# A change to a kernel

A Trainium2 kernel in raw Bass. Each change is traced through the code before it is run; then its result is given, and at the end why.

## The inputs

From the reference program:

~~~python
kernel_name = 'mk_seq_postln_d1_jaxref_r8_44db34'
~~~

The reference program's inputs, by name, type and shape:

~~~text
L0_attn_hidden_states: float32 [2, 1024, 512]
L0_attn_up_w: float32 [128, 512]
L0_attn_gate_w: float32 [128, 512]
L0_attn_local_point: float32 [128]
L0_attn_local_approx_output: float32 [512, 128]
L0_attn_fuse_weight: float32 [512, 128, 6]
L0_attn_discount_factor: float32 [6]
L0_attn_ffn_gate_w: float32 [1248, 512]
L0_attn_ffn_up_w: float32 [1248, 512]
L0_attn_ffn_down_w: float32 [512, 1248]
L0_ffn_c1_w: float32 [16, 512]
L0_ffn_c2_w: float32 [1792, 16]
L0_ffn_w1: float32 [1792, 512]
L0_ffn_w2t: float32 [1792, 512]
~~~

## The kernel

This version passes the check below. Parts that the changes do not touch are left out, as marked.

~~~python
from contextlib import ExitStack, contextmanager
import concourse.bass as bass
from concourse import mybir
F32 = mybir.dt.float32
F16 = mybir.dt.float16
BF16 = mybir.dt.bfloat16
I32 = mybir.dt.int32
U8 = mybir.dt.uint8
ALU = mybir.AluOpType
ACT = mybir.ActivationFunctionType
AX = mybir.AxisListType
P = 128
TOKENS, H, S, G = 2048, 512, 128, 6
F1, F2, RANK, SPARSITY = 1248, 1792, 16, 32
THD, EPS = 2.5, 1e-5
KC = H // P
GT = 512
GROUPS = TOKENS // GT
TPG = GT // P
# ... lines 20 to 35 left out
TERMS = G + 1
RING = 3
XT_AT = W2_AT
FUSE_AT = XT_AT + 2 * KC * GT
UG_AT = FUSE_AT + (TERMS + 1) * H
TERM_AT = UG_AT + KC * 2 * S
UNUSED_AT = TERM_AT + TERMS * GT
assert UNUSED_AT + TPG * H <= W1_AT - W1_SLOT
TOP = 13
# ... lines 45 to 52 stand in the diff
        self.engine, self.sem, self.base, self.n = engine, sem, 0, 0
    def did(self, instruction):
        instruction.then_inc(self.sem, 1)
        self.n += 1
    def settle(self):
        self.engine.wait_ge(self.sem, self.base + self.n)
# ... lines 59 to 66 left out
def program(nc, x, x_t, ug_t, point, discount, fuse_t, w1_all, c1_rep, c2_rep, w2_all, consts, out):
    ctx = ExitStack()
    with ctx:
        def sb(name, shape, dt):
            return ctx.enter_context(nc.sbuf_tensor(name, shape, dt))
        def sem(name):
            return ctx.enter_context(nc.semaphore(name))
# ... lines 74 to 76 left out
        xs = sb("xs", [P, GROUPS * 2 * KC * GT], F16)
        work = sb("work", [P, 2 * 3072], F16)
        work32 = work[:, :].bitcast(F32)
        c2_stack = sb("c2_stack", [P, F2], BF16)
        c1_parts = sb("c1_parts", [P, 2 * KC * P], F16)
# ... lines 82 to 85 left out
        point_sb = sb("point_sb", [P, 1], F32)
        disc_sb = sb("disc_sb", [P, G], F32)
# ... lines 88 to 91 left out
        ident32 = const_sb[:, 4 + SPARSITY:4 + SPARSITY + P]
        x_part, peak = sc[:, 0:4], sc[:, 5:8]
        w2_part_max = sc[:, 0:5]
        w_part = sc[:, 8:12]
        x_exp, x_scale, x_inv = sc[:, 16:20], sc[:, 20:24], sc[:, 24:28]
# ... lines 97 to 100 left out
        factor = sc[:, 53:53 + G]
        c1_part, c1_spare, c1_exp, c1_scale, c1_inv = [sc[:, i:i + 1] for i in range(59, 64)]
# ... lines 103 to 105 left out
        t_part = small[:, 0:4]
        t_exp, t_scale, t_inv, t_in = small[:, 8:12], small[:, 12:16], small[:, 16:20], small[:, 20:24]
        f_part, f_max, f_exp, f_scale, f_inv = small[:, 24:27], small[:, 27:28], small[:, 28:29], small[:, 29:30], small[:, 30:31]
        fuse_scale = small[:, 31:31 + TERMS]
        u_max, d_max, d_two, k_two, factor_max, silu_first = [small[:, i:i + 1] for i in range(38, 44)]
        def words(at, n):
            return big32[:, at:at + n]
        xt = [words(XT_AT + i * KC * GT, KC * GT) for i in range(2)]
        fuse_raw = [words(FUSE_AT + (m + 1) * H, H) for m in range(TERMS)]
        ug = words(UG_AT, KC * 2 * S)
        def fuse_part(m, part):
            at = 2 * (FUSE_AT + m * H) + part * H
            return big16[:, at:at + H]
        def term_part(m, part, a=0, n=GT):
            at = 2 * (TERM_AT + m * GT) + part * GT + a
# ... lines 121 to 127 stand in the diff
            at = 2 * W1_AT + k * 2 * H + part * H
            return lambda a, n: big16[:, bass.ds(s * (2 * W1_SLOT) + (at + a), n)]
        def w2_part(c, k, part):
            at = 2 * W2_AT + k * 2 * H + part * H
            return lambda a, n: big16[:, bass.ds(c * (2 * W2_SLOT) + (at + a), n)]
        def x_part16(g, part, kc, a=0, n=GT):
            return xs[:, bass.ds(g * (2 * KC * GT) + ((part * KC + kc) * GT + a), n)]
        act32 = [work32[:, j * GT:(j + 1) * GT] for j in range(2)]
        def act_part(pair, j, part, a=0, n=GT):
            return work[:, bass.ds((pair % 2) * (4 * GT) + (4 * GT + (2 * j + part) * GT + a), n)]
        def spare_x(g, a, n):
            return xs[:, g * 2 * KC * GT + a:g * 2 * KC * GT + a + n]
        c2_raw = spare_x(GROUPS - 2, 0, 2 * F2).bitcast(F32)
        c1_raw = spare_x(GROUPS - 1, 0, 2 * KC * P).bitcast(F32)
        c2_round = spare_x(GROUPS - 1, 2 * KC * P, F2).bitcast(BF16)
# ... lines 143 to 155 left out
        mask = big16[:, mask_at:mask_at + TPG * 2 * P].bitcast(BF16)
        def bank(name):
            return ctx.enter_context(nc.psum_tensor(name, [P, 512], F32))
        pa, pb, pick_a, pick_b = bank("pa"), bank("pb"), bank("pick_a"), bank("pick_b")
        acc = [bank(f"acc{t}") for t in range(TPG)]
# ... lines 161 to 175 stand in the diff
        factor_ready, fuse_hi, u_copied, xhi_ready = sem("factor_ready"), sem("fuse_hi"), sem("u_copied"), sem("xhi_ready")
        term_hi, c2_cast = sem("term_hi"), sem("c2_cast")
        point_negated = sem("point_negated")
        sum_copied, rows_started = sem("sum_copied"), sem("rows_started")
        silu_ready, act_hi = sem("silu_ready"), sem("act_hi")
        w1_hi, w2_hi = sem("w1_hi"), sem("w2_hi")
        x1_hi, x1t_copied, c1_hi = sem("x1_hi"), sem("x1t_copied"), sem("c1_hi")
        act_lo, peak_ready, term_lo = sem("act_lo"), sem("peak_ready"), sem("term_lo")
        fuse_lo = sem("fuse_lo")
        vstep = sem("vstep")
        delta_ready, terms_ready, banks_added = sem("delta_ready"), sem("terms_ready"), sem("banks_added")
        term_scaled, fuse_scaled, c2_rest = sem("term_scaled"), sem("fuse_scaled"), sem("c2_rest")
        max_part, x_scaled, w_scaled, xlo_ready = sem("max_part"), sem("x_scaled"), sem("w_scaled"), sem("xlo_ready")
        w1_lo, w2_lo, swiglu_ready = sem("w1_lo"), sem("w2_lo"), sem("swiglu_ready")
        x1_ready, x1_lo, z_stacked, score_used = sem("x1_ready"), sem("x1_lo"), sem("z_stacked"), sem("score_used")
        c1_scaled, c1_lo = sem("c1_scaled"), sem("c1_lo")
        f_scaled, t_scaled = sem("f_scaled"), sem("t_scaled")
        c2_stacked, mask_ready, rows_out = sem("c2_stacked"), sem("mask_ready"), sem("rows_out")
# ... lines 194 to 201 left out
        act_passed, vector_passed, tensor_passed = sem("act_passed"), sem("vector_passed"), sem("tensor_passed")
        FUSE_LOADS = ((0, 3), (3, 6), (6, TERMS))
        def u_bank(g):
            return (pa, pick_a)[g % 2]
        def delta_bank(g):
            return (pb, pick_b)[g % 2]
        def apart(engine, passed):
            engine.sem_inc(passed, 1)
        block = ctx.enter_context(nc.Block())
# ... lines 211 to 221 stand in the diff
            for dst, src in ((point_sb[:, :], point), (disc_sb[:, :], discount)):
                sp.dma_start(dst, src).then_inc(vectors_in, 16)
# ... lines 224 to 231 stand in the diff
            half = C1 // 2 * W1_SLOT
            def load_w1(i):
                sp.dma_start(w1_raw[:, i * half:(i + 1) * half], w1_all[:, i * half:(i + 1) * half]).then_inc(w1_in[i], 16)
            load_w1(0)
            for g in (2, 3):
                sp.wait_ge(delta_pre_ready, g - 1)
                sp.wait_ge(xlo_ready, g - 1)
                load_xt(g)
# ... lines 240 to 242 left out
            sp.wait_ge(rows_started, GROUPS * TPG)
            for i, (c0, c1) in enumerate(W2_PIECES):
                if c0 == 0:
                    sp.wait_ge(xlo_ready, GROUPS)
                if c1 == C2:
                    sp.wait_ge(w1_lo, 3 * C1)
                sp.dma_start(w2_raw[:, c0 * W2_SLOT:c1 * W2_SLOT], w2_all[:, c0 * W2_SLOT:c1 * W2_SLOT]).then_inc(w2_in[i], 16)
            for g in range(GROUPS - 1):
                sp.wait_ge(rows_out, TPG * (g + 1))
                sp.dma_start(out[g * GT:(g + 1) * GT, :].rearrange("(t p) m -> p t m", p=P),
                             rows[:, g * TPG:(g + 1) * TPG, :]).then_inc(out_done, 16)
            for t in range(TPG):
                tile = (GROUPS - 1) * TPG + t
                sp.wait_ge(rows_out, tile + 1)
                sp.dma_start(out[tile * P:(tile + 1) * P, :], rows[:, tile, :]).then_inc(out_done, 16)
            sp.wait_ge(out_done, 16 * (GROUPS - 1 + TPG))
        @block.tensor
        def _(pe):
            def split_product(dst, weights, g, stop=True):
                apart(pe, tensor_passed)
                for kc in range(KC):
                    for wp, xp in ((0, 0), (0, 1), (1, 0)):
                        mm = nc.tensor.matmul(dst[:, :], weights(wp)(kc * P, P), x_part16(g, xp, kc),
                                              start=(kc == 0 and wp == xp), stop=(stop and kc == KC - 1 and wp == 1))
                return mm
            def second_product(pair, j, weights, first, last, done=None, free=None):
                for t in range(TPG):
                    if free is not None:
                        pe.wait_ge(banks_added, free(t))
                    if t == 0 or free is not None:
                        apart(pe, tensor_passed)
                    for ap, wp in ((0, 0), (0, 1), (1, 0)):
                        mm = nc.tensor.matmul(acc[t][:, :], act_part(pair, j, ap, t * P, P), weights(wp)(0, H),
                                              start=(first and ap == wp), stop=(last and ap == 1))
                    if done is not None:
                        mm.then_inc(done, 1)
            ug_v = ug.rearrange("p (k s) -> p k s", k=KC)
            def peaks(i, parts, dst):
                pe.wait_ge(max_part, PEAK_PARTS[i])
                if i == 0:
                    pe.wait_ge(const_in, 16)
# ... lines 284 to 311 stand in the diff
                    if g == 0:
                        pe.wait_ge(fuse_lo, m + 1)
                    for t in range(TPG):
                        if m == 0 and g:
                            pe.wait_ge(sum_copied, (g - 1) * TPG + t + 1)
                        for tp, fp in ((0, 0), (0, 1), (1, 0)):
                            mm = nc.tensor.matmul(acc[t][:, :], term_part(m, tp, t * P, P), fuse_part(m, fp),
                                                  start=(m == 0 and tp == fp), stop=(m == G and tp == 1))
                        if m == G:
# ... lines 321 to 330 stand in the diff
                    up_and_delta(g + 1)
                taylor(g)
            def transposes(tile, dst, free):
                pe.wait_ge(x1_lo, tile + 1)
                pe.wait_ge(score_used, free)
                for part in range(2):
                    for kc in range(KC):
                        mm = nc.tensor.transpose(dst[:, :].bitcast(F16)[:, part * H + kc * P:part * H + (kc + 1) * P],
                                                 x1_part[part][:, kc * P:(kc + 1) * P], ident16[:, :])
                mm.then_inc(x1t_ready, 1)
            def z_product(tile, g, t, dst, free):
                pe.wait_ge(score_used, free)
                pe.wait_ge(x1t_copied, tile + 1)
                for kc in range(KC):
                    for wp, xp in ((0, 0), (0, 1), (1, 0)):
                        mm = nc.tensor.matmul(dst[:, 0:P], c1_parts[:, (wp * KC + kc) * P:(wp * KC + kc + 1) * P],
                                              x_part16(g, xp, kc, t * P, P),
                                              start=(kc == 0 and wp == xp), stop=(kc == KC - 1 and wp == 1))
                mm.then_inc(z_ready, 1)
            def scores(tile, k, dst):
                pe.wait_ge(z_stacked, tile + 1)
                nc.tensor.matmul(dst[:, 0:PICK_COLS], z_stack, c2_stack[:, k * PICK_COLS:(k + 1) * PICK_COLS],
                                 start=True, stop=True).then_inc(score_ready, 1)
            def unit1(g, u, tile=None, start=False, converted=False, after_gate=None):
                for j in range(2):
# ... lines 356 to 361 left out
                    split_product(pa, lambda part: w1_part(s, 0, part), g).then_inc(gate_ready, 1)
# ... lines 363 to 372 left out
                    split_product(pb, lambda part: w1_part(s, 1, part), g).then_inc(up_ready, 1)
                    if tile is not None:
                        if j == 1:
                            pe.wait_ge(score_used, tile * PICKS + (PICKS + 2))
                        scores(tile, 2 * j + 1, pick_b)
            def down(g, u, kind, tile=None):
                before = g * U1 + u - 1
                for j in range(2):
# ... lines 381 to 384 left out
                    second_product(before, j, lambda part: w1_part(slot, 2, part), first, last,
                                   done=down_ready if last else None,
                                   free=(lambda t: added(1, g - 1, t)) if first else None)
                    if tile is not None:
                        if j == 0:
                            transposes(tile, pick_a, tile * PICKS + 3)
                        else:
                            z_product(tile, g - 1, u - 1, pick_b, tile * PICKS + 4)
# ... lines 393 to 401 left out
            pe.wait_ge(u_copied, GROUPS)
            pe.wait_ge(delta_ready, GROUPS)
            for u in range(U1):
                unit1(0, u, start=(u == 0), converted=True,
                      after_gate=(lambda: peaks(PEAK_W2, [w_part[:, 2:3]], pick_b)) if u == U1 - 1 else None)
# ... lines 407 to 421 left out
            def second2(g, u, kind, after_first):
                before = g * U2 + u - 1
                for j in range(2):
# ... lines 425 to 427 left out
                    second_product(before + GROUPS * U1, j, lambda part: w2_part(c, 1, part), first, last,
# ... lines 429 to 432 left out
            def hidden(dst, c, g, unit, j):
                apart(pe, tensor_passed)
                split_product(dst, lambda part: w2_part(c, 0, part), g, stop=False)
                if j == 0:
                    pe.wait_ge(mask_ready, unit + 1)
                for t in range(TPG):
                    mm = nc.tensor.matmul(dst[:, t * P:(t + 1) * P], mask[:, (t * 2 + j) * P:(t * 2 + j + 1) * P],
                                          lower16, start=False, stop=(t == TPG - 1))
                mm.then_inc(hid_ready, 1)
            def unit2(g, u, after_first, after_hidden, after_third, kind, start=False, by_tile=False):
                for j, dst in enumerate((pa, pb)):
# ... lines 444 to 446 left out
                    hidden(dst, u * 2 + j, g, g * U2 + u, j)
                    (after_first, after_hidden)[j]()
                if kind == "phase 1":
                    before = GROUPS * U1 - 1
                    for j in range(2):
                        pe.wait_ge(act_lo, before * 2 + j + 1)
                        second_product(before, j, lambda part: w1_part(1 - j, 2, part), False, j == 1,
# ... lines 454 to 474 left out
            def z2(tile):
                return lambda: z_product(tile, GROUPS - 1, tile - (GROUPS - 1) * TPG, pick_b, tile * PICKS + 4)
# ... lines 477 to 498 left out
            for t in range(TPG):
                for j in range(2):
                    for ap, wp in ((0, 0), (0, 1), (1, 0)):
                        mm = nc.tensor.matmul(acc[t][:, :], act_part(before + GROUPS * U1, j, ap, t * P, P),
                                              w2_part(C2 - 2 + j, 1, wp)(0, H), start=False, stop=(j == 1 and ap == 1))
                mm.then_inc(sparse_ready, 1)
        @block.scalar
        def _(act):
            act.wait_ge(vectors_in, 16 * 2)
# ... lines 508 to 511 left out
                act.activation(fuse_part(m, 0), fuse_raw[m], ACT.Copy, scale=fuse_scale[:, m:m + 1]).then_inc(fuse_hi, 1)
            def x_hi(g, i):
                act.wait_ge(x_scaled, g + 1)
                act.activation(xs[:, bass.ds(g * (2 * KC * GT), KC * GT)], xt[i], ACT.Copy,
                               scale=x_scale[:, bass.ds(g, 1)]).then_inc(xhi_ready, 1)
            def make_delta(g):
                act.wait_ge(delta_pre_ready, g + 1)
                if g == 0:
# ... lines 520 to 526 stand in the diff
                    if g:
                        act.wait_ge(rows_started, (g - 1) * TPG + t + 1)
                    act.activation(taylor_sum[t], acc[t][:, :], ACT.Copy, scale=t_inv[:, g:g + 1]).then_inc(sum_copied, 1)
            def terms_high(g):
                act.wait_ge(u_ready, g + 1)
                act.wait_ge(term_scaled, g + 1)
                if g:
                    act.wait_ge(term_lo, g * TERMS + 1 - RING)
                act.activation(term[g * TERMS % RING], u_bank(g)[:, :], ACT.Copy, scale=t_in[:, g:g + 1]).then_inc(u_copied, 1)
                for m in range(TERMS):
                    n = g * TERMS + m
                    if m:
                        act.wait_ge(terms_ready, g * G + m)
                    else:
                        act.wait_ge(u_copied, g + 1)
                    if g and m < G:
                        act.wait_ge(term_used, (g - 1) * G + m + 1)
                    elif g:
                        act.wait_ge(taylor_ready, g * TPG)
# ... lines 546 to 551 stand in the diff
                        act.wait_ge(c2_rest, 1)
                        act.activation(c2_round, c2_raw, ACT.Copy).then_inc(c2_cast, 1)
                    if g == 3 and m == 2:
                        copy_sums(2)
                    if g == 3 and m == 4:
                        act.wait_ge(c2_stacked, 1)
                        x_hi(2, 0)
                    if g == 3 and m == 5:
                        x_hi(3, 1)
# ... lines 561 to 565 left out
                            act.wait_ge(w1_lo, 3 * (d - 1) + k + 1)
                        act.activation(w1_part(s, k, 0)(0, H), w1_raw[:, s * W1_SLOT + k * H:s * W1_SLOT + (k + 1) * H],
                                       ACT.Copy, scale=w_scale[:, 0:1]).then_inc(w1_hi, 1)
            make_delta(0)
            act.wait_ge(fuse_scaled, 1)
# ... lines 571 to 577 stand in the diff
            act.wait_ge(c1_scaled, 1)
            act.activation(c1_parts[:, 0:KC * P], c1_raw, ACT.Copy, scale=c1_scale).then_inc(c1_hi, 1)
            act.wait_ge(c2_in, 16)
            act.activation(c2_round, c2_raw, ACT.Copy).then_inc(c2_cast, 1)
            copy_sums(1)
# ... lines 583 to 614 left out
            def x1t_copy(g, t, src):
                act.wait_ge(x1t_ready, g * TPG + (t + 1))
                apart(act, act_passed)
                dst = xs[:, bass.ds(g * (2 * KC * GT), 2 * KC * GT)].rearrange("p (k t) -> p k t", k=2 * KC)
                act.activation(dst[:, :, bass.ds(t * P, P)], src[:, :].bitcast(F16).rearrange("p (k t) -> p k t", k=2 * KC),
# ... lines 620 to 628 left out
            def prepare(u):
                def go(at, j):
                    if at == 0:
                        if (u, j) in W1_BEFORE_UP:
                            w1_high(*W1_BEFORE_UP[u, j])
                    elif (u, j) in W1_AFTER_UP:
                        w1_high(*W1_AFTER_UP[u, j])
                    elif (u, j) == (0, 1):
                        copy_sums(3)
                    if u == U1 - 1:
                        prepare_w2(2 * j + at)
# ... lines 640 to 644 left out
            swiglu(1, 0, slots=lambda at, j: prepare_w2(4 + 2 * j + at))
# ... lines 646 to 652 left out
            def hidden(g, u, high=None, copy=None):
                for j in range(2):
# ... lines 655 to 658 left out
                    act.activation(act32[j], (pa, pb)[j][:, :], ACT.Relu, scale=HID_SCALE)
                    act.activation(act_part(GROUPS * U1 + g * U2 + u, j, 0), (pa, pb)[j][:, :], ACT.Relu,
# ... lines 661 to 678 left out
        def _(pool):
# ... lines 680 to 682 left out
            def terms_low(g):
                for m in range(TERMS):
                    n = g * TERMS + m
                    pool.wait_ge(term_hi, n + 1)
                    nc.gpsimd.tensor_tensor(term_part(m, 1), term[n % RING], term_part(m, 0), ALU.subtract).then_inc(term_lo, 1)
# ... lines 688 to 704 left out
        def _(dve):
            v = nc.vector
            steps = Steps(dve, vstep)
            step, settle = steps.did, steps.settle
# ... lines 709 to 711 left out
            def power_scales(m, e, s, inv, signal):
                m, e, s, inv = (a.bitcast(I32) for a in (m, e, s, inv))
                step(v.tensor_scalar(e, m, 0x7F800000, None, ALU.bitwise_and))
                settle()
                step(v.tensor_scalar(e, e, float((127 - 40) << 23), float((127 + 40) << 23), ALU.max, ALU.min))
                settle()
                step(v.tensor_scalar(inv, e, float(-(TOP << 23)), None, ALU.add))
                v.tensor_scalar(s, e, -1.0, float((254 + TOP) << 23), ALU.mult, ALU.add).then_inc(signal, 1)
            def take_tile(tile, t, scalar):
                r = rows[:, bass.ds(tile, 1), :].rearrange("p a m -> p (a m)")
                v.scalar_tensor_tensor(out=r, in0=acc[t][:, :], scalar=scalar, in1=r,
                                       op0=ALU.mult, op1=ALU.add).then_inc(banks_added, 1)
            def peaks(i, n, src):
                dve.wait_ge(peak_ready, i + 1)
                step(v.tensor_reduce(peak[:, 0:n], src[:, 0:n * P].rearrange("p (n k) -> p n k", n=n), axis=AX.X, op=ALU.max))
                settle()
            def small_constants():
                dve.wait_ge(const_in, 16)
                step(v.tensor_copy(ident16[:, :], ident32))
                step(v.tensor_copy(rev16[:, :], rev32))
            def rest_c2():
                dve.wait_ge(c2_cast, 1)
                v.scalar_tensor_tensor(out=c2_raw, in0=c2_round, scalar=c2_later, in1=c2_raw,
                                       op0=ALU.mult, op1=ALU.add).then_inc(c2_rest, 1)
            def stack_c2():
                dve.wait_ge(c2_cast, 2)
                v.scalar_tensor_tensor(out=c2_stack[:, :], in0=c2_round, scalar=c2_last, in1=c2_raw,
                                       op0=ALU.mult, op1=ALU.add).then_inc(c2_stacked, 1)
            def w1_max(i):
                dve.wait_ge(w1_in[i // 3], 16)
                at = (i // 3 * 5 + i % 3 * 2) * W1_SLOT
                n = (1 if i % 3 == 2 else 2) * W1_SLOT
                step(v.tensor_reduce(w1_part_max[:, i:i + 1], w1_raw[:, at:at + n], axis=AX.X, op=ALU.max,
                                     apply_absolute_value=True))
            def w1_low(d0, d1):
                for d in range(d0, d1):
                    s = C1 - 1 - d
                    for k in range(3):
                        dve.wait_ge(w1_hi, 3 * d + k + 1)
                        v.scalar_tensor_tensor(out=w1_part(s, k, 1)(0, H), in0=w1_raw[:, s * W1_SLOT + k * H:s * W1_SLOT + (k + 1) * H],
# ... lines 752 to 758 stand in the diff
                dve.wait_ge(x_scaled, GROUPS)
                settle()
                step(v.tensor_scalar(gate_out, x_inv, w_inv[:, 0:1], None, ALU.mult))
                step(v.tensor_scalar(up_out, x_scale, w_scale[:, 0:1], 2.0 ** -59, ALU.mult, ALU.mult))
                settle()
                step(v.scalar_tensor_tensor(out=spare, in0=gate_out, scalar=2.0 ** 59, in1=gate_out, op0=ALU.mult, op1=ALU.mult))
                settle()
                step(v.tensor_scalar(down_out, spare, w_inv[:, 0:1], None, ALU.mult))
                settle()
            def fuse_max(i):
                m0, m1 = FUSE_LOADS[i]
                dve.wait_ge(fuse_in[i], 16)
                step(v.tensor_reduce(f_part[:, i:i + 1], words(FUSE_AT + (m0 + 1) * H, (m1 - m0) * H), axis=AX.X, op=ALU.max,
                                     apply_absolute_value=True))
            def scale_fuse():
                dve.wait_ge(factor_ready, 1)
                step(v.tensor_reduce(factor_max, factor, axis=AX.X, op=ALU.max))
                settle()
                step(v.tensor_reduce(f_max, f_part, axis=AX.X, op=ALU.max))
                settle()
                step(v.scalar_tensor_tensor(out=f_max, in0=factor_max, scalar=1.0, in1=f_max, op0=ALU.max, op1=ALU.mult))
                settle()
                power_scales(f_max, f_exp, f_scale, f_inv, f_scaled)
                dve.wait_ge(f_scaled, 1)
# ... lines 783 to 793 stand in the diff
                dve.wait_ge(u_ready, g + 1)
                step(v.tensor_reduce(u_max, u_bank(g)[:, :], axis=AX.X, op=ALU.max, apply_absolute_value=True))
# ... lines 796 to 802 stand in the diff
                step(v.tensor_tensor(d_two, d_max, d_max, ALU.mult))
                settle()
                step(v.tensor_tensor(k_two, k_two, k_two, ALU.mult))
                step(v.tensor_tensor(d_two, d_two, d_two, ALU.mult))
                settle()
                step(v.scalar_tensor_tensor(out=d_two, in0=d_two, scalar=1.0, in1=k_two, op0=ALU.max, op1=ALU.mult))
                settle()
# ... lines 810 to 821 stand in the diff
                for m in range(1, TERMS):
                    n = g * TERMS + m
                    if m == 1:
                        dve.wait_ge(u_copied, g + 1)
                    else:
                        dve.wait_ge(terms_ready, g * G + m - 1)
# ... lines 828 to 835 stand in the diff
                    else:
                        between_terms(g, m)
            def fuse_low(m):
                dve.wait_ge(fuse_hi, m + 1)
                v.scalar_tensor_tensor(out=fuse_part(m, 1), in0=fuse_raw[m], scalar=fuse_scale[:, m:m + 1], in1=fuse_part(m, 0),
                                       op0=ALU.mult, op1=ALU.subtract).then_inc(fuse_lo, 1)
            def between_terms(g, m):
# ... lines 843 to 850 stand in the diff
                    rest_c2()
                elif g == 2 and m == 4:
                    w1_max(2)
                elif g == 3 and m == 2:
                    stack_c2()
                elif g == 3 and m in (3, 4, 5):
                    w1_max(m)
            def x_low(g):
                dve.wait_ge(xhi_ready, g + 1)
                lo = xs[:, ((g * 2 + 1) * KC) * GT:((g * 2 + 2) * KC) * GT]
                hi = xs[:, (g * 2 * KC) * GT:((g * 2 + 1) * KC) * GT]
# ... lines 862 to 880 stand in the diff
                if g == 0:
# ... lines 882 to 899 stand in the diff
            scale_phase1_sums()
            w1_low(0, W1_BEFORE)
            def swiglu(g, u, j):
                n = g * C1 + u * 2 + j
                dve.wait_ge(up_ready, n + 1)
                dve.wait_ge(silu_ready, n + 1)
                v.scalar_tensor_tensor(out=act32[j], in0=pb[:, :], scalar=up_out[:, bass.ds(g, 1)], in1=act32[j],
                                       op0=ALU.mult, op1=ALU.mult).then_inc(swiglu_ready, 1)
# ... lines 908 to 913 left out
            def moments(g, phase, tiles=range(TPG)):
# ... lines 915 to 918 left out
                settle()
# ... lines 920 to 922 left out
            def normalise(g, signal, tiles=range(TPG)):
                at = slice(tiles[0], tiles[-1] + 1)
                ve_, y_, ya_ = ve[:, at], y[:, at], ya[:, at]
                settle()
                step(v.tensor_scalar(ve_, mv[:, at, 1], EPS, None, ALU.add))
                settle()
                step(v.tensor_scalar(ya_.bitcast(I32), ve_.bitcast(I32), 1, None, ALU.logical_shift_right))
                settle()
                step(v.tensor_scalar(y_.bitcast(I32), ya_.bitcast(I32), -1.0, float(0x5F3759DF), ALU.mult, ALU.add))
                settle()
                for _ in range(NEWTON):
                    step(v.scalar_tensor_tensor(out=ya_, in0=y_, scalar=-0.5, in1=y_, op0=ALU.mult, op1=ALU.mult))
                    settle()
                    step(v.tensor_tensor(ya_, ya_, ve_, ALU.mult))
                    settle()
                    step(v.scalar_tensor_tensor(out=y_, in0=ya_, scalar=1.5, in1=y_, op0=ALU.add, op1=ALU.mult))
                    settle()
                for t in tiles:
                    v.tensor_scalar(row(g, t), row(g, t), mv[:, t, 0:1], y[:, t:t + 1],
                                    ALU.subtract, ALU.mult).then_inc(signal, 1)
            NEWTON = 3
            NORM_STEPS = 2 * TPG + 3 + 3 * NEWTON
            def x1_low(tile):
                dve.wait_ge(x1_hi, tile + 1)
                v.scalar_tensor_tensor(out=x1_part[1], in0=rows[:, bass.ds(tile, 1), :].rearrange("p a m -> p (a m)"),
                                       scalar=X1_SCALE, in1=x1_part[0], op0=ALU.mult, op1=ALU.subtract).then_inc(x1_lo, 1)
            def stack_z(tile, src):
                dve.wait_ge(z_ready, tile + 1)
                z = src[:, 0:P]
                step(v.tensor_copy(z_hi, z))
                settle()
                step(v.scalar_tensor_tensor(out=z_rest, in0=z_hi, scalar=z_later, in1=z, op0=ALU.mult, op1=ALU.add))
                settle()
                step(v.tensor_copy(z_mid, z_rest))
                settle()
                v.scalar_tensor_tensor(out=z_stack, in0=z_mid, scalar=z_last, in1=z_rest,
                                       op0=ALU.mult, op1=ALU.add).then_inc(z_stacked, 1)
            Z_STEPS, PICK_STEPS = 3, 3
            def pick(tile, k, src):
                q = tile * PICKS + k
                b = k % 2
                s = src[:, 0:PICK_COLS].rearrange("p (b j) -> p b j", j=SPARSITY)
# ... lines 965 to 967 left out
                step(v.tensor_reduce(block_max[b], s, axis=AX.X, op=ALU.max))
                settle()
                v.tensor_tensor(h, s, block_max[b].unsqueeze(2).broadcast_to([P, PB, SPARSITY]), ALU.is_equal).then_inc(score_used, 1)
                dve.wait_ge(score_used, PICKS + q + 1)
                step(v.tensor_tensor(r, h, rev16[:, :].unsqueeze(1).broadcast_to([P, PB, SPARSITY]), ALU.mult))
                settle()
                step(v.tensor_reduce(winner[:, bass.ds(tile, 1), k * PB:(k + 1) * PB].rearrange("p a b -> p (a b)"), r,
                                     axis=AX.X, op=ALU.max))
            def w2_low(c0, c1):
                dve.wait_ge(w_scaled, 2)
                with dve.Fori(c0, c1) as c:
                    for k in range(2):
                        dve.wait_ge(w2_hi, c * 2 + (k + 1))
                        v.scalar_tensor_tensor(out=w2_part(c, k, 1)(0, H), in0=big32[:, bass.ds(c * W2_SLOT + (W2_AT + W2_SHIFT + k * H), H)],
                                               scalar=w_scale[:, 1:2], in1=w2_part(c, k, 0)(0, H),
                                               op0=ALU.mult, op1=ALU.subtract).then_inc(w2_lo, 1)
            def w2_max(i):
                dve.wait_ge(w2_in[i], 16)
                c0, c1 = W2_PIECES[i]
                step(v.tensor_reduce(w2_part_max[:, i:i + 1], w2_raw[:, c0 * W2_SLOT:c1 * W2_SLOT], axis=AX.X,
                                     op=ALU.max, apply_absolute_value=True))
            def w2_peak():
                settle()
                v.tensor_reduce(w_part[:, 2:3], w2_part_max, axis=AX.X, op=ALU.max).then_inc(max_part, 1)
# ... lines 992 to 1120 left out
        for at, cut in ((0, piece // 3), (2, piece % 3)):
# ... lines 1122 to 1126 left out
def kernel(L0_attn_hidden_states, L0_attn_up_w, L0_attn_gate_w, L0_attn_local_point, L0_attn_local_approx_output,
# ... lines 1128 to 1134 left out
    X = a(L0_attn_hidden_states).reshape(TOKENS, H)
# ... lines 1136 to 1146 left out
    ug = np.concatenate([a(L0_attn_up_w), a(L0_attn_gate_w)], axis=0)
# ... lines 1148 to 1162 left out
    args = [nc.dram_tensor(f"in_{k}", arrays[k].shape, F32, kind="ExternalInput").ap() for k in INPUTS]
    args.append(nc.dram_tensor("out_0", (TOKENS, H), F32, kind="ExternalOutput").ap())
# ... lines 1165 to 1167 left out
~~~

## The check

Each version is built for the chip and then run in the instruction-level simulator with its race detector on. The run must end, and the outputs must be finite and agree with the reference within bounds. A version can fail by a data race, a semaphore race, a deadlock, NaN or inf, wrong values, a read of memory that it has not written, or a refusal by the build. The simulator fills memory that was never written with NaN and refuses most reads of bytes that still belong to an earlier tile. The race detector takes semaphore waits and drains, with what follows from them, as order. Queue order serves between TensorE's matmuls and transposes, except in the row-tile case below; on another engine it does not order a compute instruction's write after an earlier compute instruction's read, whatever the distance. It also counts as data races, when nothing orders them, two engines on one PSUM bank and 32-partition quadrant, reads included; two matmuls from different row tiles of one tiling mode into one bank and quadrant; and two Pool instructions in which different Q7 cores both read or both write the same 16 partitions, the cores being counted from each operand's start partition. A wait on an engine's compute instruction covers its earlier compute instructions. Most reads of SBUF or PSUM bytes last written under another tensor's name are refused, padding included.

## Change 1, to the kernel above

~~~diff
--- before.py
+++ after.py
@@ -45,8 +45,8 @@
 X1_SCALE = 2.0 ** 9
 HID_SCALE = 2.0 ** -17
 CONST_COLS = 4 + SPARSITY + P
-PEAK_PARTS = (2, 5, 7, 9, 10, 11)
-PEAK_W1, PEAK_W2 = GROUPS, GROUPS + 1
+PEAK_PARTS = (2, 3, 5, 7, 9, 10, 11)
+PEAK_X1, PEAK_W1, PEAK_W2 = 2, GROUPS + 1, GROUPS + 2
 LOWER = 2.0 ** 34
 class Steps:
     def __init__(self, engine, sem):
@@ -121,7 +121,7 @@
             return big16[:, at:at + n]
         taylor_sum = [words(UNUSED_AT + t * H, H) for t in range(TPG)]
         term = [work32[:, i * GT:(i + 1) * GT] for i in range(RING)]
-        delta, keep, delta_keep = [work32[:, (RING + i) * GT:(RING + i + 1) * GT] for i in range(3)]
+        delta_size = work32[:, RING * GT:(RING + 1) * GT]
         w1_raw = words(W1_AT - W1_SLOT, C1 * W1_SLOT)
         w2_raw = words(W2_AT + W2_SHIFT, C2 * W2_SLOT)
         def w1_part(s, k, part):
@@ -161,15 +161,14 @@
         pick_bank = [pick_a, pick_b]
         fuse_in = [sem(f"fuse_in{i}") for i in range(3)]
         vectors_in, const_in, small_in, c2_in = [sem(n) for n in ("vectors_in", "const_in", "small_in", "c2_in")]
-        first_in = [sem(f"first_in{kc}") for kc in range(KC)]
-        second_in = [sem(f"second_in{kc}") for kc in range(KC)]
-        xt_in = [sem("xt_in0"), sem("xt_in1")]
+        ug_in = [sem(f"ug_in{kc}") for kc in range(KC)]
+        xt_in = [[sem(f"xt_in{g}_{kc}") for kc in range(KC)] for g in range(GROUPS)]
         rows_in = [sem(f"rows_in{g}") for g in range(GROUPS)]
         w1_in = [sem("w1_in0"), sem("w1_in1")]
         w2_in = [sem(f"w2_in{i}") for i in range(5)]
         out_done = sem("out_done")
         u_ready, delta_pre_ready, taylor_ready = sem("u_ready"), sem("delta_pre_ready"), sem("taylor_ready")
-        term_used = sem("term_used")
+        term_used, delta_sized = sem("term_used"), sem("delta_sized")
         gate_ready, up_ready, down_ready = sem("gate_ready"), sem("up_ready"), sem("down_ready")
         x1t_ready, z_ready, score_ready = sem("x1t_ready"), sem("z_ready"), sem("score_ready")
         hid_ready, sparse_ready = sem("hid_ready"), sem("sparse_ready")
@@ -211,11 +210,11 @@
         @block.sync
         def _(sp):
             for kc in range(KC):
-                sp.dma_start(ug[:, kc * 2 * S:(kc + 1) * 2 * S], ug_t[:, kc * 2 * S:(kc + 1) * 2 * S]).then_inc(first_in[kc], 16)
-                sp.dma_start(xt[0][:, kc * GT:(kc + 1) * GT], x_t[:, kc, 0:GT]).then_inc(first_in[kc], 16)
+                sp.dma_start(ug[:, kc * 2 * S:(kc + 1) * 2 * S], ug_t[:, kc * 2 * S:(kc + 1) * 2 * S]).then_inc(ug_in[kc], 16)
+                sp.dma_start(xt[0][:, kc * GT:(kc + 1) * GT], x_t[:, kc, 0:GT]).then_inc(xt_in[0][kc], 16)
             def load_xt(g):
-                sp.dma_start(xt[g % 2].rearrange("p (k t) -> p k t", k=KC),
-                             x_t[:, :, g * GT:(g + 1) * GT]).then_inc(xt_in[g % 2], 16)
+                for kc in range(KC):
+                    sp.dma_start(xt[g % 2][:, kc * GT:(kc + 1) * GT], x_t[:, kc, g * GT:(g + 1) * GT]).then_inc(xt_in[g][kc], 16)
             def load_rows(g):
                 sp.dma_start(rows[:, g * TPG:(g + 1) * TPG, :],
                              x[g * GT:(g + 1) * GT, :].rearrange("(t p) m -> p t m", p=P)).then_inc(rows_in[g], 16)
@@ -224,8 +223,7 @@
             for i, (m0, m1) in enumerate(FUSE_LOADS):
                 sp.dma_start(words(FUSE_AT + (m0 + 1) * H, (m1 - m0) * H), fuse_t[:, m0 * H:m1 * H]).then_inc(fuse_in[i], 16)
             sp.dma_start(const_sb[:, :], consts).then_inc(const_in, 16)
-            for kc in range(KC):
-                sp.dma_start(xt[1][:, kc * GT:(kc + 1) * GT], x_t[:, kc, GT:2 * GT]).then_inc(second_in[kc], 16)
+            load_xt(1)
             sp.dma_start(c1_raw, c1_rep).then_inc(small_in, 16)
             sp.dma_start(c2_raw, c2_rep).then_inc(c2_in, 16)
             load_rows(0)
@@ -284,28 +282,38 @@
                 for c, part in enumerate(parts):
                     mm = nc.tensor.matmul(dst[:, c * P:(c + 1) * P], part.broadcast_to([P, P]), ident32, start=True, stop=True)
                 mm.then_inc(peak_ready, 1)
-            def group_peaks(g):
-                pe.wait_ge(delta_ready, g + 1)
-                parts = [x_part[:, g:g + 1], t_part[:, g:g + 1]]
-                if g == 1:
-                    parts.append(c1_part)
-                peaks(g, parts, delta_bank(g))
+            def group_peaks(g, m):
+                if g == 0 and m == 4:
+                    pe.wait_ge(terms_ready, G)
+                    peaks(1, [t_part[:, 1:2]], delta_bank(0))
+                elif g == 0 and m == 5:
+                    peaks(PEAK_X1, [x_part[:, 1:2], c1_part], u_bank(0))
+                elif g and m == 5:
+                    pe.wait_ge(terms_ready, (g + 1) * G)
+                    if g + 1 < GROUPS:
+                        peaks(g + 2, [x_part[:, g + 1:g + 2], t_part[:, g + 1:g + 2]], delta_bank(g))
+                    else:
+                        peaks(PEAK_W1, [w_part[:, 0:1]], pb)
             def up_and_delta(g):
+                if g == 2:
+                    pe.wait_ge(c1_scaled, 1)
                 if g >= 2:
-                    pe.wait_ge(xt_in[g % 2], 16)
-                    pe.wait_ge(u_copied, g - 1)
-                    pe.wait_ge(delta_ready, g - 1)
+                    pe.wait_ge(terms_ready, (g - 1) * G)
                 for dst, col, done in ((u_bank(g), 0, u_ready), (delta_bank(g), S, delta_pre_ready)):
+                    if col and g >= 2:
+                        pe.wait_ge(t_scaled, g)
+                        pe.wait_ge(x_scaled, g)
                     for kc in range(KC):
                         if g == 0 and col == 0:
-                            pe.wait_ge(first_in[kc], 32)
-                        if g == 1 and col == 0:
-                            pe.wait_ge(second_in[kc], 16)
+                            pe.wait_ge(ug_in[kc], 16)
+                        if col == 0:
+                            pe.wait_ge(xt_in[g][kc], 16)
                         mm = nc.tensor.matmul(dst[:, :], ug_v[:, kc, col:col + S], xt[g % 2][:, kc * GT:(kc + 1) * GT],
                                               start=(kc == 0), stop=(kc == KC - 1))
                     mm.then_inc(done, 1)
                     if col == 0 and g == 1:
-                        group_peaks(0)
+                        pe.wait_ge(delta_ready, 1)
+                        peaks(0, [x_part[:, 0:1], t_part[:, 0:1]], acc[TPG - 1])
             def taylor(g):
                 for m in range(TERMS):
                     pe.wait_ge(term_lo, g * TERMS + m + 1)
@@ -321,10 +329,7 @@
                             mm.then_inc(taylor_ready, 1)
                     if m < G:
                         mm.then_inc(term_used, 1)
-                    if g + 1 < GROUPS and m == (4 if g == 2 else G):
-                        group_peaks(g + 1)
-                    if g == 3 and m == 5:
-                        peaks(PEAK_W1, [w_part[:, 0:1]], pick_b)
+                    group_peaks(g, m)
             up_and_delta(0)
             for g in range(GROUPS):
                 if g + 1 < GROUPS:
@@ -520,7 +525,8 @@
                     act.wait_ge(point_negated, 1)
                 else:
                     act.wait_ge(terms_ready, g * G)
-                act.activation(delta, delta_bank(g)[:, :], ACT.Identity, bias=point_sb[:, 0:1]).then_inc(delta_ready, 1)
+                act.activation(delta_size, delta_bank(g)[:, :], ACT.Abs, bias=point_sb[:, 0:1]).then_inc(delta_sized, 1)
+                act.activation(delta_bank(g)[:, :], delta_bank(g)[:, :], ACT.Identity, bias=point_sb[:, 0:1]).then_inc(delta_ready, 1)
             def copy_sums(g):
                 for t in range(TPG):
                     act.wait_ge(taylor_ready, g * TPG + t + 1)
@@ -546,6 +552,8 @@
                     act.activation(term_part(m, 0), term[n % RING], ACT.Copy).then_inc(term_hi, 1)
                     if g == 0 and m < G:
                         fuse_high(m + 1)
+                    if g == 0 and m == 4:
+                        x_hi(0, 0)
                     if g == 1 and m == 1:
                         x_hi(1, 1)
                     if g == 2 and m == 5:
@@ -571,7 +579,6 @@
             fuse_high(0)
             terms_high(0)
             make_delta(1)
-            x_hi(0, 0)
             copy_sums(0)
             terms_high(1)
             make_delta(2)
@@ -752,7 +759,7 @@
                                                scalar=w_scale[:, 0:1], in1=w1_part(s, k, 0)(0, H),
                                                op0=ALU.mult, op1=ALU.subtract).then_inc(w1_lo, 1)
             def scale_phase1():
-                peaks(PEAK_W1, 1, pick_b)
+                peaks(PEAK_W1, 1, pb)
                 power_scales(peak[:, 0:1], w_exp[:, 0:1], w_scale[:, 0:1], w_inv[:, 0:1], w_scaled)
             def scale_phase1_sums():
                 dve.wait_ge(w_scaled, 1)
@@ -783,11 +790,8 @@
                 step(v.tensor_copy(fuse_scale[:, 0:1], f_scale))
                 v.tensor_scalar(fuse_scale[:, 1:TERMS], factor, f_scale, None, ALU.mult).then_inc(fuse_scaled, 1)
             def x_max(g):
-                if g < 2:
-                    for kc in range(KC):
-                        dve.wait_ge(*((first_in[kc], 32), (second_in[kc], 16))[g])
-                else:
-                    dve.wait_ge(xt_in[g % 2], 16)
+                for kc in range(KC):
+                    dve.wait_ge(xt_in[g][kc], 16)
                 v.tensor_reduce(x_part[:, g:g + 1], xt[g % 2], axis=AX.X, op=ALU.max,
                                 apply_absolute_value=True).then_inc(max_part, 1)
             def measure(g):
@@ -796,7 +800,7 @@
                 if g == 0:
                     fuse_max(1)
                 dve.wait_ge(delta_ready, g + 1)
-                step(v.tensor_reduce(d_max, delta, axis=AX.X, op=ALU.max, apply_absolute_value=True))
+                step(v.tensor_reduce(d_max, delta_bank(g)[:, :], axis=AX.X, op=ALU.max, apply_absolute_value=True))
             def bound_terms(g):
                 settle()
                 step(v.tensor_scalar(k_two, d_max, THD, 1.0, ALU.min, ALU.max))
@@ -810,12 +814,16 @@
                 step(v.scalar_tensor_tensor(out=d_two, in0=d_two, scalar=f_inv, in1=u_max, op0=ALU.mult, op1=ALU.mult))
                 settle()
                 v.tensor_copy(t_part[:, g:g + 1], d_two).then_inc(max_part, 1)
-                step(v.scalar_tensor_tensor(out=keep, in0=delta, scalar=-THD, in1=delta, op0=ALU.is_ge, op1=ALU.mult))
-                settle()
-                step(v.scalar_tensor_tensor(out=delta_keep, in0=delta, scalar=THD, in1=keep, op0=ALU.is_le, op1=ALU.mult))
+            def keep_delta(g):
+                dve.wait_ge(delta_sized, g + 1)
+                step(v.scalar_tensor_tensor(out=u_bank(g)[:, :], in0=delta_size, scalar=THD, in1=delta_bank(g)[:, :],
+                                            op0=ALU.is_le, op1=ALU.mult))
             def scale_terms(g):
-                peaks(g, 3 if g == 1 else 2, delta_bank(g))
-                power_scales(peak[:, 1:2], t_exp[:, g:g + 1], t_scale[:, g:g + 1], t_inv[:, g:g + 1], t_scaled)
+                if g == 1:
+                    peaks(1, 1, delta_bank(0))
+                else:
+                    peaks(g + 1 if g else 0, 2, delta_bank(g - 1) if g else acc[TPG - 1])
+                power_scales(peak[:, 0:1] if g == 1 else peak[:, 1:2], t_exp[:, g:g + 1], t_scale[:, g:g + 1], t_inv[:, g:g + 1], t_scaled)
                 dve.wait_ge(t_scaled, g + 1)
                 v.tensor_tensor(t_in[:, g:g + 1], t_scale[:, g:g + 1], f_inv, ALU.mult).then_inc(term_scaled, 1)
             def make_terms(g):
@@ -828,8 +836,9 @@
                     if n >= RING:
                         dve.wait_ge(term_lo, n + 1 - RING)
                     if m == 5:
+                        keep_delta(g)
                         settle()
-                    v.tensor_tensor(term[n % RING], term[(n - 1) % RING], delta_keep if m >= 5 else delta,
+                    v.tensor_tensor(term[n % RING], term[(n - 1) % RING], (u_bank if m >= 5 else delta_bank)(g)[:, :],
                                     ALU.mult).then_inc(terms_ready, 1)
                     if g == 0:
                         fuse_low(m)
@@ -843,8 +852,8 @@
                 if g == 1:
                     if m == 2:
                         x_low(1)
-                    elif m == 3:
-                        scale_c1()
+                    elif m == 4:
+                        w1_max(0)
                     elif m == 6:
                         low_c1()
                 elif g == 2 and m == 2:
@@ -862,19 +871,16 @@
                 v.scalar_tensor_tensor(out=lo, in0=xt[g % 2], scalar=x_scale[:, g:g + 1], in1=hi,
                                        op0=ALU.mult, op1=ALU.subtract).then_inc(xlo_ready, 1)
             def scale_c1():
-                power_scales(peak[:, 2:3], c1_exp, c1_scale, c1_inv, c1_scaled)
+                power_scales(peak[:, 1:2], c1_exp, c1_scale, c1_inv, c1_scaled)
             def low_c1():
                 dve.wait_ge(c1_hi, 1)
                 v.scalar_tensor_tensor(out=c1_parts[:, KC * P:2 * KC * P], in0=c1_raw, scalar=c1_scale,
                                        in1=c1_parts[:, 0:KC * P], op0=ALU.mult, op1=ALU.subtract).then_inc(c1_lo, 1)
+            dve.wait_ge(vectors_in, 16 * 2)
+            v.tensor_scalar(point_sb[:, 0:1], point_sb[:, 0:1], -1.0, None, ALU.mult).then_inc(point_negated, 1)
+            x_max(0)
+            fuse_max(0)
             for g in range(GROUPS):
-                if g == 0:
-                    dve.wait_ge(vectors_in, 16 * 2)
-                    v.tensor_scalar(point_sb[:, 0:1], point_sb[:, 0:1], -1.0, None, ALU.mult).then_inc(point_negated, 1)
-                    x_max(0)
-                    fuse_max(0)
-                if g == 1:
-                    x_low(0)
                 if g >= 2:
                     x_max(g)
                 measure(g)
@@ -882,18 +888,24 @@
                     fuse_max(2)
                     scale_fuse()
                 bound_terms(g)
-                if g in (1, 2):
-                    w1_max(g - 1)
-                scale_terms(g)
-                power_scales(peak[:, 0:1], x_exp[:, g:g + 1], x_scale[:, g:g + 1], x_inv[:, g:g + 1], x_scaled)
-                if g == 0:
-                    fuse_low(0)
-                make_terms(g)
-                if g == 0:
+                if g == 1:
                     x_max(1)
                     small_constants()
                     dve.wait_ge(small_in, 16)
                     v.tensor_reduce(c1_part, c1_raw, axis=AX.X, op=ALU.max, apply_absolute_value=True).then_inc(max_part, 1)
+                if g == 2:
+                    w1_max(1)
+                scale_terms(g)
+                if g == 1:
+                    peaks(PEAK_X1, 2, u_bank(0))
+                power_scales(peak[:, 0:1], x_exp[:, g:g + 1], x_scale[:, g:g + 1], x_inv[:, g:g + 1], x_scaled)
+                if g == 0:
+                    fuse_low(0)
+                if g == 1:
+                    scale_c1()
+                make_terms(g)
+                if g == 0:
+                    x_low(0)
             settle()
             v.tensor_reduce(w_part[:, 0:1], w1_part_max, axis=AX.X, op=ALU.max).then_inc(max_part, 1)
             scale_phase1()
~~~

### Trace

1. Hunks in order.
- PEAK_PARTS becomes (2, 3, 5, 7, 9, 10, 11); PEAK_X1 is 2, PEAK_W1 is 5, PEAK_W2 is 6.
- `delta`, `keep`, `delta_keep` go; `delta_size` is one slot of work32.
- `first_in`/`second_in` become `ug_in[kc]` and `xt_in[g][kc]`; `delta_sized` is new.
- SP: loads of ug and xt signal the new semaphores, one DMA each.
- PE: `group_peaks(g, m)` replaces the old form; peaks go to acc[3], pb, pa, pick_b; `up_and_delta` has new waits.
- ACT: `make_delta` writes Abs to `delta_size`, then Identity in place in the delta bank; `x_hi(0, 0)` moves to g 0, m 4.
- DVE: PEAK_W1 read from pb; `x_max`, `measure`, `keep_delta`, `scale_terms`, `make_terms`, `between_terms`, `scale_c1` and the group loop are rearranged.

2. Peak counts. Does max_part meet each entry in order? DVE issues x_max(0) and t_part 0 (2), t_part 1 (3), x_max(1) and c1 (5), x_max(2) and t_part 2 (7), x_max(3) and t_part 3 (9), w1 (10), w2 (11). PE calls peaks 0 inside up_and_delta(1), 1 at taylor(0) m=4, 2 at m=5, 3 at taylor(1), 4 at taylor(2), 5 at taylor(3). DVE consumes 0, 1, 2, 3, 4, 5 in that order, and each source bank agrees: acc[3]; pb; pa; pick_b; pb; pb.

3. Load semaphores. Each `xt_in[g][kc]` and `ug_in[kc]` gets one DMA of 16 and is waited at 16, so no partial count can be filled by another DMA. load_xt(2) overwrites xt[0] after delta_pre_ready 1 (PE reads) and xlo_ready 1, which follows x_max(0) and, through xhi_ready 1, ACT's read. load_xt(3) is the same with 2 and 2.

4. Deadlock at the first groups. PE at taylor(0) m=4 waits for terms_ready 6 and max_part 3. The latter needs bound_terms(1), thus delta_ready 2, thus ACT past terms_high(0). In terms_high(0), g 0 has no term_used wait, and x_hi(0, 0) needs x_scaled 1, set before make_terms(0). x_low(0) after make_terms(0) finds xhi_ready 1. Then make_delta(1) has delta_pre_ready 2, issued by PE before taylor(0). The cycle does not exist. At m=5 max_part 5 precedes scale_terms(1) on DVE, so peaks 2 can run.

5. Deadlock in the middle. up_and_delta(2) waits for c1_scaled 1, terms_ready 6, t_scaled 2 and x_scaled 2; DVE reaches them after peaks 1 and 2, both already issued. low_c1 at g 1, m 6 waits for c1_hi; ACT first does make_delta(2), needing terms_ready 12, which is incremented by the product just before low_c1. delta_pre_ready 3 comes from up_and_delta(2), free by then. up_and_delta(3) needs t_scaled 3, served by peaks 3 in taylor(1). No cycle in the printed lines.

6. Bank reuse across engines. pb at peaks 1: DVE's last reads of delta 0 are m=4 and keep_delta, covered by terms_ready 6. pa at peaks 2: u_copied 1 precedes make_terms(0), and m=5 and 6 read pa before terms_ready 6. pa at up_and_delta(2): c1_scaled follows DVE's read of the peaks. acc[3]: taylor(0) needs term_lo 1, which follows DVE's scale_terms(0). For peaks 5 in pb the next PE write is the up product; its weights need w1_lo, incremented after scale_phase1. The exact wait there is in omitted lines 356 to 372.

7. keep_delta. in0 is SBUF, in1 is PSUM and out is fp32 PSUM, so there is one PSUM tensor input, which the Trainium skill's PSUM page allows. The write to u_bank(g) follows ACT's read, by `dve.wait_ge(u_copied, g + 1)` at m=1, and DVE's own measure read, by the settles in bound_terms. The following `settle()` orders the m=5 read. For `delta_size`, rewriting by make_delta(g+1) waits for terms_ready (g+1)*G, later than keep_delta(g). Abs against 2.5 equals the old two-sided test.

8. make_delta itself. ACT issues
`act.activation(delta_size, delta_bank(g)[:, :], ACT.Abs, ...).then_inc(delta_sized, 1)`
and directly behind it
`act.activation(delta_bank(g)[:, :], delta_bank(g)[:, :], ACT.Identity, ...).then_inc(delta_ready, 1)`.
For g=0 the first reads all 512 columns of pb on 128 partitions; the second writes those same columns and partitions. Is there a wait on `delta_sized` between them? None on ACT: `delta_sized` is waited only by DVE in keep_delta, at m=5, much later. The waits ahead of both (delta_pre_ready, point_negated or terms_ready) concern other engines. No drain stands between them and `apart` is not called.

9. Could the queue close it? The check's rule says queue order serves between TensorE's matmuls and transposes, except in the row-tile case, and on another engine does not order a write after an earlier read, whatever the distance. This is exactly that: a read of pb by Abs, then a write of pb by Identity, on ScalarE. The Identity's own read of the bank is inside the same instruction and is no issue. In the old code the single activation only read the bank and wrote SBUF, so the hazard is new. Nearby code is consistent with the strict rule: make_terms waits for `terms_ready` up to m-1 before a ring slot is rewritten, and normalise settles after every step.

10. Does any data dependence create an order indirectly? Identity reads the PSUM written by PE, not `delta_size`, so it depends on nothing Abs produces. The pair is unordered for g = 0, 1, 2 and 3.

11. Remaining places. w1_max(0) at g 1, m 4 waits for w1_in[0], loaded before load_xt(2). scale_c1 takes peak column 1, written by the two-part PEAK_X1 reduction, and its c1 is the second part; right. scale_terms(1) takes peak column 0; its power_scales finish (t_scaled 2 waited) before the next peaks overwrite column 0. These close.

12. Weighing. Values, counts and progress hold on the printed lines. The one fault found is the in-place Identity write of the delta bank behind the Abs read with no wait on `delta_sized`. It is met on every schedule in the first make_delta(0), ahead of any output. The forecast is a data race report on pb.

Verdict before the run: it fails with a data race (chance of passing: 9 in 100).

### Result

The version passed the check.

## Why change 1 passed

A near version failed with a data race:

~~~text
PsumBankConflict: PSUM bank conflict (core 0): Activation READ(pb) and the earlier DVE READ(pb) both use PSUM bank 1, partitions 0-31, and nothing orders them: the earlier instruction is DVE instruction #37 and engine Activation is only synchronized with DVE instructions through #36.
Prior Instruction I-6874 : DVE TensorTensor wait:S[terms_ready]>=1 out=[dt.float32@work_set+1024:[[3072, 128], [1, 512]]] in=[dt.float32@work_set+512:[[3072, 128], [1, 512]], dt.float32@pb_set:[[512, 128], [1, 512]]] op=AluOpType.mult  update:S[terms_ready]++1
[cut]
~~~

From that version to this one (the hunks that bear on the fault; 4 others are left out):

~~~diff
--- before.py
+++ after.py
@@ -522,10 +524,8 @@
                 if g == 0:
                     act.wait_ge(point_negated, 1)
+                else:
+                    act.wait_ge(terms_ready, g * G)
+                act.activation(delta_size, delta_bank(g)[:, :], ACT.Abs, bias=point_sb[:, 0:1]).then_inc(delta_sized, 1)
                 act.activation(delta_bank(g)[:, :], delta_bank(g)[:, :], ACT.Identity, bias=point_sb[:, 0:1]).then_inc(delta_ready, 1)
-            def size_delta(g):
-                act.wait_ge(delta_ready, g + 1)
-                if g:
-                    act.wait_ge(terms_ready, g * G)
-                act.activation(delta_size, delta_bank(g)[:, :], ACT.Abs).then_inc(delta_sized, 1)
             def copy_sums(g):
                 for t in range(TPG):
@@ -553,6 +553,4 @@
                     if g == 0 and m < G:
                         fuse_high(m + 1)
-                    if m == 1:
-                        size_delta(g)
                     if g == 0 and m == 4:
                         x_hi(0, 0)
~~~

The easiest place to break is the extra read of the delta bank. The passing version has `make_delta` issue the `ACT.Abs` read just ahead of the in-place Identity, whose `then_inc(delta_ready, 1)` also covers the earlier Abs. DVE reads that group's delta only after `dve.wait_ge(delta_ready, g + 1)` in `measure`, so neither of these two ScalarE accesses overlaps those reads.

The near version put the read in `size_delta`, called at `m == 1` of `terms_high`. There ACT waited for `delta_ready` and, at g=0, terms_ready 1, while DVE's next product, waiting for terms_ready 1, also read the bank. That is DVE #37: it reads pb and writes `work_set+1024`, the third ring slot. ACT is synchronized only through #36. The check counts two engines' reads of one bank and quadrant as a race, and the Trainium skill's PSUM page says such read pairs collide.

The Abs-then-Identity pair on ScalarE has no semaphore between its two parts, yet passes. The likely reason is that Identity itself reads the same bytes in the same order before writing them. No message names this pair.

On a chip. No chip run of this version is shown, and a pass in the simulator leaves that open.

The trace in hindsight. The forecast was wrong. Step 9 failed at "This is exactly that". Its next sentence, "The Identity's own read of the bank is inside the same instruction and is no issue", set aside the fact that likely distinguishes this pair from a plain write after a read, and the step assumed the stated rule covered an in-place update. `act.activation(delta_bank(g)[:, :], delta_bank(g)[:, :], ...)` has identical output and input, and Abs reads that same pattern immediately before, so each element's Identity read stands between the Abs read and the write. Step 10's "depends on nothing Abs produces" is true, but it does not make the check report the pair.

Steps 6 and 8 never asked whether ACT's Abs and DVE's reads share a bank in time, which is where the near version failed; `delta_ready` on the later ACT instruction closes it.

To carry over. When an added read of a PSUM bank moves to another engine's timeline, check that waits or drains, with what follows from them, order it against every access by the other engine to the same bank and quadrant, reads included. When a same-engine write follows a read, look whether the writer first reads those same bytes in the same order before calling it a race; here such a pair passed.
